# A change to a kernel

A Trainium2 kernel in raw Bass. Each change is traced through the code before it is run; then its result is given, and at the end why.

## The inputs

From the reference program:

~~~python
kernel_name = 'mk_hybrid_d1_jaxref_r4_5c9068'
~~~

The reference program's inputs, by name, type and shape:

~~~text
L0_attn_a_x: float32 [4, 1024, 256]
L0_attn_a_ln_gamma: float32 [256]
L0_attn_a_ln_beta: float32 [256]
L0_attn_a_w_qkv: float32 [256, 768]
L0_attn_a_b_qkv: float32 [768]
L0_attn_a_w_out: float32 [256, 256]
L0_attn_a_b_out: float32 [256]
L0_attn_b_Wk: float32 [64, 256]
L0_attn_b_Wv: float32 [64, 256]
L0_attn_b_Wq: float32 [64, 256]
L0_attn_b_Wo: float32 [256, 64]
L0_attn_b_ckw: float32 [64, 4]
L0_attn_b_ckb: float32 [64]
L0_attn_b_cvw: float32 [64, 4]
L0_attn_b_cvb: float32 [64]
L0_attn_b_cqw: float32 [64, 4]
L0_attn_b_cqb: float32 [64]
L0_attn_b_mW1: float32 [64, 64]
L0_attn_b_mW2: float32 [64, 64]
L0_attn_b_aW: float32 [64, 256]
L0_attn_b_ab: float32 [64]
L0_attn_b_eW: float32 [64, 256]
L0_attn_b_eb: float32 [64]
L0_attn_b_tW: float32 [64, 256]
L0_attn_b_tb: float32 [64]
L0_attn_b_norm_g: float32 [256]
L0_attn_b_gW: float32 [256, 256]
L0_attn_b_gb: float32 [256]
L0_ffn_weight: float32 [256, 256]
~~~

## The kernel

This version passes the check below. Parts that the changes do not touch are left out, as marked.

~~~python
from contextlib import ExitStack
import numpy as np
import concourse.bass as bass
from concourse import mybir
ALU = mybir.AluOpType
ACT = mybir.ActivationFunctionType
AX = mybir.AxisListType
F32 = mybir.dt.float32
BF16 = mybir.dt.bfloat16
P = 128
B, T, C = 4, 1024, 256
TOK = B * T
H, HD = 16, 16
CH = C // P
CHUNK = 512
NCH = TOK // CHUNK
TPC = CHUNK // P
NT = TOK // P
LN_EPS = 1e-5
RMS_EPS = 1e-6
class Steps:
    def __init__(self, eng, sem):
        self.eng, self.sem, self.base, self.k = eng, sem, 0, 0
    def at(self, base):
        self.base, self.k = base, 0
# ... lines 26 to 31 left out
COL_K, COL_Q, COL_V = 8, 13, 18
COL_GATE_B = 23
NCOLS = 26
# ... lines 35 to 38 left out
def moments(dve, steps, src, stats, mv, ready, passed):
    n = src.shape[1]
    for i in range(n):
        steps.did(dve.bn_stats(stats[:, i, :], src[:, i, :]))
    steps.settle()
    dve.sem_inc(passed, 1)
    for i in range(n):
        ins = dve.bn_aggr(mv[:, i, :], stats[:, i, :])
    ins.then_inc(ready, 1)
def normalise(dve, src, mv, rstd, dst, ready):
    n = src.shape[1]
# ... lines 50 to 57 stand in the diff
        col = col.unsqueeze(len(col.shape))
    return col.to_broadcast(shape)
def inverse_deviation(pool, steps, var, const, tmp, rstd, ready):
    steps.did(pool.tensor_tensor(tmp, var, scalar(const, S_LN_EPS, tmp.shape), ALU.add))
    steps.settle()
    pool.tensor_tensor(rstd, tmp, scalar(const, S_MINUS_HALF, rstd.shape), ALU.pow).then_inc(ready, 1)
def project(nc, x, w_qkv, cols, rows, const, qk_parts, v_all, xres):
    with ExitStack() as ctx:
        def sb(name, shape, dt=F32):
            return ctx.enter_context(nc.sbuf_tensor(name, shape, dt))
        sems = []
        ctx.callback(retire, nc, sems)
        def sem(name):
            sems.append(nc.alloc_semaphore("p1_" + name))
            return sems[-1]
# ... lines 73 to 76 left out
        hT = sb("hT", [P, 2, CH, CHUNK])
        res = sb("res", [P, 2, TPC, C])
        stats = sb("stats", [P, 2, TPC, 6])
        mv, rstd = sb("mv", [P, 2, TPC, 2]), sb("rstd", [P, 2, TPC])
# ... lines 81 to 83 left out
        ps_t = ctx.enter_context(nc.psum_tensor("ps_t", [P, CH, CHUNK], F32))
        ps_qk = ctx.enter_context(nc.psum_tensor("ps_qk", [P, 4, CHUNK], F32))
        ps_v = ctx.enter_context(nc.psum_tensor("ps_v", [P, 2, 2, C], F32))
        w_in, x_in = sem("weights_loaded"), [sem("x_loaded_even"), sem("x_loaded_odd")]
        y_ready, h_ready, hT_ready = sem("y_ready"), sem("h_ready"), sem("hT_ready")
        y_added, hT_turned, v_ready = sem("y_added"), sem("hT_in_psum"), sem("v_in_psum")
# ... lines 90 to 93 left out
        v_taken, own, pool_own = sem("v_taken"), sem("vector_steps"), sem("pool_steps")
        res_ready, res_out, passed = sem("res_ready"), sem("res_stored"), sem("passed")
        xres_c = xres.rearrange("(n i p) c -> n p i c", i=TPC, p=P)
        x_c = x.rearrange("(n i p) c -> n p i c", i=TPC, p=P)
        ROUNDS = NCH // 2
# ... lines 99 to 101 left out
            def load(r, s):
                sp.wait_ge(y_added, 2 * r + s)
                sp.dma_start(xin[:, s], x_c[2 * r + s]).then_inc(x_in[s], 16)
# ... lines 105 to 136 left out
            def norm_h(r, s):
                n = 2 * r + s
                dve.wait_ge(rstd_y, n + 1)
                dve.wait_ge(hT_turned, n)
                normalise(dve, y[:, s], mv[:, 1], rstd[:, 1], h[:, s], h_ready)
# ... lines 142 to 158 left out
            def step(r, s, after):
                steps.at(2 * TPC * (2 * r + s + 2))
                if after:
                    norm_x(r + 1, s)
                rests(r, s)
                if after:
                    norm_y(r + 1, s)
                values(r, s)
                if after:
                    norm_h(r + 1, s)
# ... lines 169 to 182 left out
            def deviation(r, s, k, var_ready, ready):
                n = 2 * r + s
                pool.wait_ge(var_ready, n + 1)
                steps.at(2 * n + k)
                inverse_deviation(pool, steps, mv[:, k, :, 1], const, tmp[:], rstd[:, k], ready)
# ... lines 188 to 200 left out
            def step(r, s, after):
                if after:
                    deviation(r + 1, s, 0, var_x, rstd_x)
                lows(r, s)
                if after:
                    deviation(r + 1, s, 1, var_y, rstd_y)
                    residual(r + 1, s)
# ... lines 208 to 282 left out
GH = 4
NG = B * H // GH
CG = GH * HD
QC = T // CHUNK
# ... lines 287 to 291 left out
MROW = PAIRS * HD
ROWS = MROW + 2
SLOTS = 3
# ... lines 295 to 301 stand in the diff
        def sem(name):
            return ctx.enter_context(nc.semaphore("p2_" + name))
        q_st = [sb(f"q_stack{i}", [ROWS, GH, T], BF16) for i in range(SLOTS)]
        k_st = [sb(f"k_stack{i}", [ROWS, GH, T], BF16) for i in range(SLOTS)]
        v_st = [sb(f"v_ones{i}", [P, KT, GH, 2 * HD]) for i in range(SLOTS)]
        prob = [sb(f"prob{i}", [P, GH, CHUNK]) for i in range(P_RING)]
        maxes = sb("maxes", [P, M_MMS // 2, 2])
# ... lines 309 to 315 stand in the diff
        stack_in = [sem(f"stack{i}_loaded") for i in range(SLOTS)]
        ones_set, v_set = sem("ones_set"), sem("v_placed")
        m_ready, m_taken, m_turned = sem("scores_for_max"), sem("max_taken"), sem("max_turned")
        m_in = [sem(f"max_rows_placed{i}") for i in range(QC)]
        m_stored = [sem(f"max_stored{i}") for i in range(QC)]
        neg_rows = nc.dram_tensor("neg_rows", (QC, 32, P), BF16).ap()
# ... lines 322 to 328 stand in the diff
        def _(sp):
            def load(g, slot):
                for qk, stack, part in ((0, q_st, Q_PART), (1, k_st, K_PART)):
                    src = qk_parts[qk, bass.ds(g * CG, CG)].rearrange("(h d) a t -> d a h t", d=HD)
                    for i in range(PAIRS):
                        sp.dma_start(stack[slot][i * HD:(i + 1) * HD], src[:, part[i]]).then_inc(stack_in[slot], 16)
            def place_max(g, slot, qc):
# ... lines 336 to 339 left out
                sp.dma_start(q_st[slot][MROW:ROWS, :, qc * CHUNK:(qc + 1) * CHUNK],
                             neg_rows[qc].rearrange("(a h t) q -> a h (t q)", a=2, h=GH)).then_inc(m_in[qc], 16)
# ... lines 342 to 347 stand in the diff
                        sp.wait_ge(exp_done, EXPS * g + 2)
                    load(g + 2, (u + 2) % SLOTS)
                if not first:
# ... lines 351 to 362 left out
            for g in range(3):
                group(g, g, first=g == 0)
            with sp.Fori(1, 4) as it:
                for u in range(3):
# ... lines 367 to 373 stand in the diff
            def place_v(g, slot, first=False):
                if not first:
# ... lines 376 to 394 stand in the diff
                    for kt in range(KT):
                        n = UNITS * g + KT * qc + kt
                        act.wait_ge(pv_done, n)
                        for pair in range(2):
                            act.wait_ge(s_ready, 2 * n + pair + 1)
                            act.activation(prob[(UNITS * u + KT * qc + kt) % P_RING][:, 2 * pair:2 * pair + 2], ps_s[:, pair],
                                           ACT.Exp, scale=HD ** -0.5).then_inc(exp_done, 1)
# ... lines 402 to 509 left out
HALF = 64
LO, HI = slice(0, HALF), slice(HALF, P)
MC = 128
# ... lines 513 to 519 stand in the diff
        def sem(name):
# ... lines 521 to 529 stand in the diff
        sig_e, sig_a, sig_t, relu_t, soft = (sb(n, [P, CHUNK]) for n in ("sig_e", "sig_a", "sig_t", "relu_t", "soft"))
        eta, keep = sb("eta", [P, CHUNK]), sb("keep", [P, CHUNK])
        E, fz, kT = sb("E", [P, TPC, MC]), sb("fz", [P, TPC, MC]), sb("kT", [P, TPC, HALF])
        squares = sb("squares", [P, TPC, HALF])
        ab, C_, G, aqb = ([sb(f"{k}{s}", [P, CHUNK]) for s in range(2)] for k in ("ab", "C", "G", "aqb"))
        kce, vT = [sb(f"kce{s}", [P, TPC, P]) for s in range(2)], [sb(f"vT{s}", [P, TPC, HALF]) for s in range(2)]
        small = [sb(f"small{s}", [P, TPC, 6]) for s in range(2)]
        ps_a = ctx.enter_context(nc.psum_tensor("p3_a", [P, 2, 2, C], F32))
# ... lines 538 to 629 stand in the diff
                n = 2 * r + s
# ... lines 631 to 642 stand in the diff
                n = 2 * r + s
                tiles = bass.ds(TPC * n, TPC)
                pool.wait_ge(scanned, n + 1)
                pool.wait_ge(q_dup[s], 16 * r + 16)
                pool.tensor_tensor(aqb[s][:], ab[s][:], q_c[s][:], ALU.mult)
                pool.wait_ge(kv_taken, n + 1)
                for j in range(2):
# ... lines 650 to 669 stand in the diff
            for k in range(3):
                act.activation(pre[k][0][:, 0:HALO], cols[LO, 0:HALO], ACT.Copy, scale=0.0).then_inc(halo_set, 1)
            def copy_zT(r, s):
                act.wait_ge(zT_turned, 2 * r + s + 1)
                act.activation(zT[:], ps_t[:], ACT.Copy).then_inc(zT_ready, 1)
# ... lines 675 to 688 stand in the diff
                    if j == 1:
                        act.activation(relu_t[HI], ps_p[HI, 1], ACT.Relu, bias=bias(1))
                        act.activation(dst[HI], ps_p[HI, 1], ACT.Abs, bias=bias(1)).then_inc(acts, 1)
                    else:
                        act.activation(dst[HI], ps_p[HI, j], ACT.Sigmoid, bias=bias(j)).then_inc(acts, 1)
                act.wait_ge(acts, 3 * n + 3)
                act.activation(sig_t[HI], sig_t[HI], ACT.Sigmoid).then_inc(act_own, 1)
                if s:
                    for k in range(3):
                        ins = act.activation(pre[k][1][:, 0:HALO], pre[k][0][:, CHUNK:], ACT.Copy)
# ... lines 699 to 707 stand in the diff
                act.wait_ge(mean_ready, 2 * n + 2)
# ... lines 709 to 718 stand in the diff
                act.wait_ge(own_k, TPC * n)
                kv = ps_p[:, 3].rearrange("p (k i d) -> p k i d", k=2, d=HALF)
                act.activation(vT[s][:], kv[:, 1], ACT.Copy)
# ... lines 722 to 737 stand in the diff
        @block.vector
# ... lines 739 to 798 stand in the diff
                    ins = dve.tensor_tensor_scan(E[:, i], eta[:, c], const["minus_ident"][:], 0.0, ALU.mult, ALU.add)
                scan_steps.did(ins)
                scan_steps.settle()
# ... lines 802 to 808 left out
                tiles = bass.ds(TPC * n, TPC)
# ... lines 810 to 814 left out
                dve.tensor_copy(small[s][:, :, 3:4], fz[:, :, MC - 1:]).then_inc(scanned, 1)
                dve.wait_ge(kq_ready, n + 1)
                dve.tensor_tensor(G[s][:], ps_p[:, 2], C_[s][:], ALU.mult).then_inc(g_ready, 1)
                dve.wait_ge(kv_taken, n + 1)
                dve.wait_ge(own_k, TPC * n)
                for i in range(TPC):
                    ins = dve.tensor_tensor_reduce(squares[:, i], kT[:, i], kT[:, i], 1.0, 0.0, ALU.mult, ALU.add,
                                                   small[s][:, i, SMALL_K2:SMALL_K2 + 1])
# ... lines 823 to 857 stand in the diff
                    for c in range(CH):
                        ins = pe.matmul(ps_a[:, i // 2, i % 2], src[:, c, i * P:(i + 1) * P], weights[:, c], start=c == 0, stop=c == CH - 1)
# ... lines 860 to 866 left out
            def turn_z(r, s):
                n = 2 * r + s
                pe.wait_ge(z_ready, n + 1)
                pe.wait_ge(hT_ready, n)
                turn(z, zT_turned)
# ... lines 872 to 878 stand in the diff
                pe.wait_ge(h_ready, n + 1)
                pe.wait_ge(zT_ready, n + 1)
                turn(hid, hT_turned)
            def projections(r, s):
                n = 2 * r + s
                pe.wait_ge(hT_ready, n + 1)
                pe.wait_ge(gate_ready, 2 * n)
# ... lines 886 to 892 stand in the diff
                pe.wait_ge(acts, 3 * n + 3)
                for j, sig in enumerate((sig_e, sig_a)):
                    pe.matmul(ps_p[:, j], const["mean"][HI], sig[HI], start=True, stop=True).then_inc(mean_ready, 1)
            def memory_products(r, s):
# ... lines 897 to 907 left out
                ins.then_inc(kq_ready, 1)
                for k, src in enumerate((k_c[s], v_c[s])):
                    for i in range(TPC):
# ... lines 911 to 936 stand in the diff
            return ctx.enter_context(nc.sbuf_tensor("p0_" + name, shape, dt))
        sems = []
        ctx.callback(retire, nc, sems)
        def sem(name):
            sems.append(nc.alloc_semaphore("p0_" + name))
            return sems[-1]
        wt, size, small, ones = sb("wt", [P, CH, C]), sb("size", [P, CH, C]), sb("small", [P, 8]), sb("ones", [P, P])
        ps = ctx.enter_context(nc.psum_tensor("p0_ps", [P, 1], F32))
        vec_in, w_in, made, row_sums, total, own = map(sem, ("vectors", "weight", "pool_steps", "row_sums", "total", "vector_steps"))
        block = ctx.enter_context(nc.Block())
        @block.sync
        def _(sp):
            sp.dma_start(wt[:], w["w_ffn"].rearrange("(g p) n -> p g n", p=P)).then_inc(w_in, 16)
            sp.dma_start(cols[:], w["cols"]).then_inc(vec_in, 16)
# ... lines 951 to 996 left out
def remember(nc, const, rows, w, mem, x2, hidT, out):
    with ExitStack() as ctx:
        def sb(name, shape, dt=F32):
            return ctx.enter_context(nc.sbuf_tensor("p4_" + name, shape, dt))
        def sem(name):
            return ctx.enter_context(nc.semaphore("p4_" + name))
        def two(name, shape):
            return [sb(f"{name}{s}", shape) for s in range(2)]
        kv, vT, kce, small = two("kv", [P, B, MC]), two("vT", [P, B, HALF]), two("kce", [P, B, P]), two("small", [P, B, 6])
        aqb, G, C_, ab = two("aqb", [P, B, MC]), two("G", [P, B, MC]), two("C", [P, B, MC]), two("ab", [P, B, MC])
        xr, hT = two("x", [P, B, C]), two("hT", [P, CH, B, P])
# ... lines 1008 to 1010 left out
        sgF, sgT, aT, ds, u = sb("sgF", [P, B, MC]), sb("sgT", [P, B, HALF]), sb("aT", [P, B, HALF]), sb("ds", [P, B, HALF]), sb("u", [P, B, HALF])
# ... lines 1012 to 1017 left out
        gate, gated, z, zT = sb("gate", [P, B, C]), sb("gated", [P, B, C]), sb("z", [P, B, C]), sb("zT", [P, CH, B * P])
# ... lines 1019 to 1021 left out
        stats, mv, rstd, tmp = sb("stats", [P, B, 6]), sb("mv", [P, B, 2]), sb("rstd", [P, B]), sb("tmp", [P, B])
# ... lines 1023 to 1029 left out
        z_ready, sg_ready, aF_ready, aT_ready = map(sem, ("z1_in_psum", "sigmoids_and_w2", "aF", "aT"))
        p_ready, e_ready, da_ready, pool_ready = map(sem, ("predictions_in_psum", "eF_and_eT", "da_in_psum", "mixer_slope_ace"))
        squares_a, squares_e, norm_ready, pow_ready, g_ready, st_ready, ws_ready = map(sem, (
            "a_norms", "e_norms", "gradient_norms", "inverse_norms", "gradients", "states_in_psum", "states"))
        z2_ready, sg2_ready, h_ready, ah_ready, G2_ready, hab_ready, r_ready, rF_ready = map(sem, (
            "z2_in_psum", "sigmoid_2", "h", "ah_in_psum", "G2", "h_scaled", "r_in_psum", "rF"))
        gate_ready, o_ready, ms_ready, rms_ready, gate_taken, gated_ready, x3_ready = map(sem, (
            "gate_in_psum", "out_in_psum", "mean_squares", "inverse_rms", "gate", "gate_normed", "x3"))
        y_ready, var_ready, rstd_ready, zn_ready, zT_turned, zT_ready, f_ready, x4_ready, x4_out = map(sem, (
            "y", "variance", "rstd", "z", "zT_in_psum", "zT", "ffn_in_psum", "x4", "x4_stored"))
        da_taken, passed = sem("da_taken"), sem("passed")
        NORM_STEPS, WEIGHTS = B + 4, 16 * 4
        own_n, own_s, own_p, own_a = map(sem, ("norm_steps", "stats_steps", "pool_steps", "pool_slope_steps"))
        passed_dve = sem("passed_dve")
        tok = lambda a: a.rearrange("(b c p) n -> c p b n", b=B, p=P)
# ... lines 1045 to 1167 left out
            def step(c, s, chain=True, outputs=True):
                t = 1 - s
                if chain: c1(c, s)
                if outputs: o1(c - 1, t)
                if chain: c2(c, s)
                if outputs: o2(c - 1, t)
                if chain: c3(c, s)
                if outputs:
                    gates(c - 1, t)
                    o3(c - 1, t)
                    o4(c - 1, t)
                if chain: c4(c, s)
                if outputs:
                    turn(c - 1, t)
                    ffn(c - 1, t)
# ... lines 1183 to 1219 left out
            def copy_zT(c):
                act.wait_ge(zT_turned, c + 1)
                act.activation(zT[:], ps_g[:], ACT.Copy).then_inc(zT_ready, 1)
            def step(c, s, chain=True, outputs=True):
                if chain: c1(c, s)
                if outputs: sigmoid2(c - 1)
                if chain:
                    squares(aT, 0, aT_ready, c + 1, squares_a)
                    squares(eT, 1, e_ready, 2 * c + 2, squares_e)
                if outputs:
                    r_out(c - 1)
                    mean_squares(c - 1)
                if chain: c4(c, s)
                if outputs: copy_zT(c - 1)
# ... lines 1234 to 1280 left out
            def deviation(c):
                pool.wait_ge(var_ready, c + 1)
                steps = Steps(pool, own_p)
                steps.at(2 * c + 1)
                inverse_deviation(pool, steps, mv[:, :, 1], const, tmp[:], rstd[:], rstd_ready)
            def step(c, s, chain=True, outputs=True):
                t = 1 - s
                if chain: c1(c, s)
                if outputs: scale_h(c - 1, t)
                if outputs: norm_gate(c - 1)
                if chain: c4(c)
                if outputs:
                    inverse_rms(c - 1)
                    deviation(c - 1)
# ... lines 1295 to 1301 left out
        def _(dve):
# ... lines 1303 to 1370 left out
            def add_ffn(c, s):
                for k in range(2):
                    dve.wait_ge(f_ready, 2 * c + k + 1)
                    x_k = xr[s][:, 2 * k:2 * k + 2]
                    dve.tensor_tensor(x_k, x_k, ps_o[:, k], ALU.add).then_inc(x4_ready, 1)
            def step(c, s, chain=True, outputs=True):
                t = 1 - s
                if chain: c1(c, s)
                if outputs: o1(c - 1, t)
                if chain: c2(c, s)
                if outputs:
                    o2(c - 1, t)
                    take_gate(c - 1)
                if chain: c3(c, s)
                if outputs:
                    combine(c - 1, t)
                    finish(c - 1, t)
                    add_ffn(c - 1, t)
# ... lines 1389 to 1395 left out
def build(nc, t, out):
    with ExitStack() as ctx:
        def sb(name, shape, dt=F32):
            return ctx.enter_context(nc.sbuf_tensor(name, shape, dt))
        def dram(name, shape, dt=F32):
            return nc.dram_tensor(name, shape, dt).ap()
        cols, rows = sb("cols", [P, NCOLS]), sb("rows", [P, 4, C])
        const = {"ident": sb("ident", [P, P]), "minus_ident": sb("minus_ident", [P, P]), "ident2": sb("ident2", [P, HALF]),
                 "zeros": sb("zeros", [P, MC]), "mean": sb("mean", [P, P]), "scalars": sb("scalars", [P, len(SCALARS)]),
# ... lines 1405 to 1420 stand in the diff
    attn = lambda n: inp["L0_attn_a_" + n]
    memo = lambda n: inp["L0_attn_b_" + n]
# ... lines 1423 to 1425 left out
    cols = np.zeros((P, NCOLS), np.float32)
    for v, at in ((attn("ln_gamma"), COL_GAMMA), (attn("ln_beta"), COL_BETA), (attn("b_qkv")[:2 * C], COL_BQK)):
        cols[:, at:at + v.size // P] = v.reshape(-1, P).T
    for at, n in ((COL_K, "ck"), (COL_Q, "cq"), (COL_V, "cv")):
# ... lines 1430 to 1451 left out
~~~

## The check

Each version is built for the chip and then run in the instruction-level simulator with its race detector on. The run must end, and the outputs must be finite and agree with the reference within bounds. A version can fail by a data race, a semaphore race, a deadlock, NaN or inf, wrong values, a read of memory that it has not written, or a refusal by the build. The simulator fills memory that was never written with NaN and refuses most reads of bytes that still belong to an earlier tile.

## Change 1, to the kernel above

~~~diff
--- before.py
+++ after.py
@@ -50,8 +50,8 @@
     for i in range(n):
         ins = dve.tensor_scalar(dst[:, i, :], src[:, i, :], mv[:, i, 0:1], rstd[:, i:i + 1], ALU.subtract, ALU.mult)
     ins.then_inc(ready, 1)
-SCALARS = (-0.5, LN_EPS, RMS_EPS, 1.0)
-S_MINUS_HALF, S_LN_EPS, S_RMS_EPS, S_ONE = range(4)
+SCALARS = (-0.5, LN_EPS, RMS_EPS, 1.0, -1.0)
+S_MINUS_HALF, S_LN_EPS, S_RMS_EPS, S_ONE, S_MINUS_ONE = range(5)
 def scalar(const, which, shape):
     col = const["scalars"][:, which:which + 1]
     for _ in shape[2:]:
@@ -295,7 +295,7 @@
 P_RING = 3
 M_RING = 3
 M_MMS = GH * (CHUNK // P) * (T // CHUNK)
-def attend(nc, qk_parts, v_all, oT):
+def attend(nc, const, qk_parts, v_all, oT, invT):
     with ExitStack() as ctx:
         def sb(name, shape, dt=F32):
             return ctx.enter_context(nc.sbuf_tensor(name, shape, dt))
@@ -309,7 +309,7 @@
         maxm = sb("maxm", [P, M_MMS // 2])
         neg = sb("neg_max", [P, 2, M_MMS // 2], BF16)
         negT = [sb(f"neg_maxT{i}", [P, 32], BF16) for i in range(QC)]
-        o_sb = [sb(f"o_sb{i}", [P, CHUNK]) for i in range(QC)]
+        o_sb, inv_sb = ([sb(f"{k}{i}", [P, CHUNK]) for i in range(QC)] for k in ("o_sb", "inv_sb"))
         ps_s = ctx.enter_context(nc.psum_tensor("ps_s", [P, 2, 2, CHUNK], F32))
         ps_m = ctx.enter_context(nc.psum_tensor("ps_m", [P, M_RING, CHUNK], F32))
         ps_o = ctx.enter_context(nc.psum_tensor("ps_o", [P, CHUNK], F32))
@@ -322,7 +322,8 @@
         s_ready = sem("scores_for_exp")
         exp_done, pv_done = sem("exp_done"), sem("pv_done")
         o_taken, o_out = sem("o_taken"), [sem(f"o_stored{i}") for i in range(QC)]
-        own, pool_own = sem("vector_steps"), sem("pool_steps")
+        own, inverted = sem("vector_steps"), sem("inverses")
+        inv_out = [sem(f"inverses_stored{i}") for i in range(QC)]
         EXPS, UNITS = 2 * QC * KT, QC * KT
         block = ctx.enter_context(nc.Block())
         @block.sync
@@ -342,6 +343,8 @@
             def store(g, qc):
                 sp.wait_ge(o_taken, QC * g + qc + 1)
                 sp.dma_start(oT[bass.ds(g * P, P), qc * CHUNK:(qc + 1) * CHUNK], o_sb[qc][:]).then_inc(o_out[qc], 16)
+                sp.wait_ge(inverted, QC * g + qc + 1)
+                sp.dma_start(invT[bass.ds(g * P, P), qc * CHUNK:(qc + 1) * CHUNK], inv_sb[qc][:]).then_inc(inv_out[qc], 16)
             def group(g, u, load_ahead=True, first=False, last=False):
                 if load_ahead:
                     if not first:
@@ -367,7 +370,7 @@
                     group(3 * it + u, u)
             for g in range(12, NG):
                 group(g, g % 3, load_ahead=g + 2 < NG, last=g == NG - 1)
-            for s in o_out:
+            for s in (*o_out, *inv_out):
                 sp.wait_ge(s, 16 * NG)
         @block.gpsimd
         def _(pool):
@@ -376,19 +379,32 @@
                     pool.wait_ge(pv_done, UNITS * (g - 2) + 2)
                 pool.tensor_copy(v_st[slot][:, :, :, 0:HD],
                                  v_all[:, bass.ds(g, 1)].rearrange("p g k (h d) -> p (g k) h d", d=HD)).then_inc(v_set, 1)
+            def invert(g, qc):
+                pool.wait_ge(o_taken, QC * g + qc + 1)
+                pool.wait_ge(inv_out[qc], 16 * g)
+                pool.tensor_tensor(inv_sb[qc][:], o_sb[qc][:], scalar(const, S_MINUS_ONE, [P, CHUNK]), ALU.pow).then_inc(inverted, 1)
             for i in range(SLOTS):
                 pool.memset(v_st[i][:, :, :, HD:], 1.0).then_inc(ones_set, 1)
                 place_v(i, i, first=True)
+            invert(0, 0)
             with pool.Fori(1, 5) as it:
                 for u in range(3):
-                    place_v(3 * it + u, u)
+                    g = 3 * it + u
+                    place_v(g, u)
+                    invert(g - 3, 1)
+                    invert(g - 2, 0)
             place_v(NG - 1, 0)
+            for g in range(NG - 4, NG):
+                if g > NG - 4:
+                    invert(g, 0)
+                invert(g, 1)
         @block.scalar
         def _(act):
             act.sem_inc(exp_done, 2)
             def take_o(g, qc):
                 act.wait_ge(pv_done, UNITS * g + KT * (qc + 1) + 2)
                 act.wait_ge(o_out[qc], 16 * g)
+                act.wait_ge(inverted, QC * g)
                 act.activation(o_sb[qc][:], ps_o[:], ACT.Copy).then_inc(o_taken, 1)
             def group(g, u, first=False):
                 for qc in range(QC):
@@ -513,7 +529,7 @@
 NM = T // MC
 SMALL_C, SMALL_E, SMALL_AB, SMALL_F, SMALL_THETA, SMALL_K2 = range(6)
 HALO = 3
-def mix(nc, const, cols, w, oT, xres, x2, hidT_out, mem):
+def mix(nc, const, cols, w, oT, invT, xres, x2, hidT_out, mem):
     with ExitStack() as ctx:
         def sb(name, shape, dt=F32):
             return ctx.enter_context(nc.sbuf_tensor("p3_" + name, shape, dt))
@@ -521,9 +537,10 @@
             return ctx.enter_context(nc.semaphore("p3_" + name))
         w_out, w_t, w_p = sb("w_out", [P, CH, C]), const["ternary"], sb("w_p", [P, CH, 3 * P])
         o = [sb(f"o{s}", [P, CH, CHUNK]) for s in range(2)]
-        osum = sb("osum", [P, CH, CHUNK])
-        xr = [sb(f"x{s}", [P, TPC, C]) for s in range(2)]
-        z, hid, zT, hT = sb("z", [P, TPC, C]), sb("hid", [P, TPC, C]), sb("zT", [P, CH, CHUNK]), sb("hT", [P, CH, CHUNK])
+        inv = [sb(f"inverse_sums{s}", [P, CH, CHUNK]) for s in range(2)]
+        x_in_t, x1_t, x2_t = ([sb(f"{k}{s}", [P, TPC, C]) for s in range(2)] for k in ("x_in", "x1", "x2"))
+        z, hid, zT = sb("z", [P, TPC, C]), sb("hid", [P, TPC, C]), sb("zT", [P, CH, CHUNK])
+        hT = [sb(f"hT{s}", [P, CH, CHUNK]) for s in range(2)]
         stats, mv, rstd, tmp = sb("stats", [P, 2, TPC, 6]), sb("mv", [P, 2, TPC, 2]), sb("rstd", [P, 2, TPC]), sb("tmp", [P, TPC])
         pre = [[sb(f"pre_{k}{s}", [HALF, HALO + CHUNK]) for s in range(2)] for k in "kqv"]
         k_c, v_c, q_c = ([sb(f"{k}_c{s}", [P if k == "q" else HALF, CHUNK]) for s in range(2)] for k in "kvq")
@@ -538,92 +555,82 @@
         ps_t = ctx.enter_context(nc.psum_tensor("p3_t", [P, CH, CHUNK], F32))
         ps_p = ctx.enter_context(nc.psum_tensor("p3_p", [P, 4, CHUNK], F32))
         w_in, o_in, x_in = sem("weights"), [sem("o0"), sem("o1")], [sem("x0"), sem("x1")]
-        sum_in = sem("inverse_sums_loaded")
         o_div, w_ready, var_z, rstd_z, z_ready, zT_turned, zT_ready, f_ready = map(sem, (
             "o_divided", "w_out_in_psum", "var_z", "rstd_z", "z", "zT_in_psum", "zT", "ffn_in_psum"))
-        x2_out, var_h, rstd_h, h_ready, hT_turned, hT_ready, hT_out = map(sem, (
-            "x2_stored", "var_h", "rstd_h", "hid", "hidT_in_psum", "hidT", "hidT_stored"))
+        var_h, rstd_h, h_ready, hT_turned, hT_ready = map(sem, ("var_h", "rstd_h", "hid", "hidT_in_psum", "hidT"))
+        x2_out, hT_out = [sem("x2_stored0"), sem("x2_stored1")], [sem("hidT_stored0"), sem("hidT_stored1")]
         p_ready, acts, act_own, conv, soft_ready, mean_ready, gate_ready, th_ready, th_taken, kv_ready, kv_taken = map(sem, (
             "projections_in_psum", "projection_banks_read", "activations_steps", "convolved", "softplus", "gate_means_in_psum",
             "gates", "theta_in_psum", "theta_taken", "kvT_in_psum", "kvT_taken"))
-        kq_ready, g_ready, scanned, moved, pool_own, fz_set, halo_set, pre_ready = map(sem, (
-            "kq_in_psum", "G", "scans", "kv_moved", "pool_steps", "zeros_set", "halos_set", "oldest_taps"))
-        added, own_z, own_h, own_c, own_s, own_k = map(sem, (
-            "added_to_x", "stats_z_steps", "stats_h_steps", "convolution_steps", "scan_steps", "k_norms"))
-        sums, inverse = sb("sums", [P, CHUNK]), nc.dram_tensor("inverse_sums", (B * H, T), F32).ap()
-        sums_moved, inverted = map(sem, ("sums_moved", "inverse_sums"))
+        kq_ready, g_ready, scanned, pool_own, fz_set, halo_set, pre_ready = map(sem, (
+            "kq_in_psum", "G", "scans", "pool_steps", "zeros_set", "halos_set", "oldest_taps"))
+        added_w, added_f, own_z, own_h, own_c, own_s, own_k = map(sem, (
+            "added_to_x1", "added_to_x2", "stats_z_steps", "stats_h_steps", "convolution_steps", "scan_steps", "k_norms"))
         q_dup = [sem("q_doubled0"), sem("q_doubled1")]
         mem_done = sem("pool_memory_terms")
         ln_ready = sem("ln_ready")
-        passed_sp, passed, terms_out, TERMS = sem("passed_sp"), sem("passed"), [sem("terms_stored0"), sem("terms_stored1")], 16 * 7
+        passed, terms_out, TERMS = sem("passed"), [sem("terms_stored0"), sem("terms_stored1")], 16 * 9
         ROUNDS = NCH // 2
-        o_rows = oT.rearrange("(g h two d) t -> g h two d t", h=GH, two=2, d=HD)
         tok = lambda a: a.rearrange("(n i p) c -> n p i c", i=TPC, p=P)
         block = ctx.enter_context(nc.Block())
         @block.sync
         def _(sp):
-            def load(r, s):
-                n = 2 * r + s
-                sp.wait_ge(h_ready, n)
-                sp.sem_inc(passed_sp, 1)
-                sp.wait_ge(x2_out, 16 * n)
-                for g in range(NG // B):
-                    src = oT[bass.ds((NG // B * r + g) * P, P), s * CHUNK:(s + 1) * CHUNK].rearrange(
-                        "(h two d) t -> two h d t", two=2, d=HD)[0]
-                    sp.dma_start(o[s][HALF * (g % 2):HALF * (g % 2) + HALF, g // 2], src).then_inc(o_in[s], 16)
-                sp.wait_ge(o_div, n + 1)
+            def load(r, s, first=False):
+                n = 2 * r + s
+                if not first:
+                    sp.wait_ge(added_w, 2 * n - 2)
                 for c in range(CH):
-                    src = inverse[bass.ds(H * r + H // CH * c, H // CH), s * CHUNK:(s + 1) * CHUNK]
-                    sp.dma_start(osum[:, c], src.unsqueeze(1).to_broadcast([H // CH, HD, CHUNK])).then_inc(sum_in, 16)
-                sp.dma_start(xr[s][:], tok(xres)[2 * r + s]).then_inc(x_in[s], 16)
-            def stores(r, s):
-                n = 2 * r + s
-                sp.wait_ge(hT_ready, n + 1)
-                sp.dma_start(hidT_out[r, :, :, s * CHUNK:(s + 1) * CHUNK], hT[:]).then_inc(hT_out, 16)
+                    def heads_of(rows):
+                        return rows[bass.ds((NG // B * r + 2 * c) * P, 2 * P), s * CHUNK:(s + 1) * CHUNK].rearrange(
+                            "(h two d) t -> two h d t", two=2, d=HD)
+                    sp.dma_start(o[s][:, c], heads_of(oT)[0]).then_inc(o_in[s], 16)
+                    sp.dma_start(inv[s][:, c], heads_of(invT)[1]).then_inc(o_in[s], 16)
+                sp.dma_start(x_in_t[s][:], tok(xres)[2 * r + s]).then_inc(x_in[s], 16)
+            def store_x2(r, s):
+                sp.wait_ge(added_f, 2 * (2 * r + s) + 2)
+                sp.dma_start(tok(x2)[2 * r + s], x2_t[s][:]).then_inc(x2_out[s], 16)
+            def store_hT(r, s):
+                sp.wait_ge(hT_ready, 2 * r + s + 1)
+                sp.dma_start(hidT_out[r, :, :, s * CHUNK:(s + 1) * CHUNK], hT[s][:]).then_inc(hT_out[s], 16)
+            def store_terms(r, s):
+                n = 2 * r + s
+                at, tiles = bass.ds(CHUNK * n, CHUNK), bass.ds(TPC * n, TPC)
                 sp.wait_ge(conv, 3 * n + 3)
-                at = bass.ds(CHUNK * n, CHUNK)
-                sp.dma_start(mem["kv"][LO, at], k_c[s][:]).then_inc(moved, 16)
-                sp.dma_start(mem["kv"][HI, at], v_c[s][:]).then_inc(moved, 16)
                 sp.dma_start(q_c[s][HI], q_c[s][LO]).then_inc(q_dup[s], 16)
-                tiles = bass.ds(TPC * n, TPC)
+                sp.dma_start(mem["kv"][LO, at], k_c[s][:]).then_inc(terms_out[s], 16)
+                sp.dma_start(mem["kv"][HI, at], v_c[s][:]).then_inc(terms_out[s], 16)
                 sp.wait_ge(g_ready, n + 1)
                 for name, tile in (("ab", ab), ("C", C_), ("G", G)):
                     sp.dma_start(mem[name][:, at], tile[s][:]).then_inc(terms_out[s], 16)
                 sp.wait_ge(own_k, TPC * n + TPC)
                 sp.dma_start(mem["small"][:, tiles], small[s][:]).then_inc(terms_out[s], 16)
                 sp.wait_ge(mem_done, n + 1)
-                sp.dma_start(mem["vT"][:, tiles], vT[s][:]).then_inc(terms_out[s], 16)
+                for name, tile in (("vT", vT), ("kce", kce)):
+                    sp.dma_start(mem[name][:, tiles], tile[s][:]).then_inc(terms_out[s], 16)
                 sp.dma_start(mem["aqb"][:, at], aqb[s][:]).then_inc(terms_out[s], 16)
-                sp.dma_start(mem["kce"][:, tiles], kce[s][:]).then_inc(terms_out[s], 16)
-            def store_x2(r, s):
-                sp.wait_ge(added, 4 * (2 * r + s) + 4)
-                sp.dma_start(tok(x2)[2 * r + s], xr[s][:]).then_inc(x2_out, 16)
+            load(0, 0, first=True)
             sp.dma_start(w_out[:], w["w_out"].rearrange("(g p) n -> p g n", p=P)).then_inc(w_in, 16)
+            load(0, 1, first=True)
             sp.dma_start(w_p[:], w["w_p"].rearrange("(g p) n -> p g n", p=P)).then_inc(w_in, 16)
-            sp.dma_start(sums[:], oT.rearrange("(h r) (j t) -> r h j t", r=2 * HD, j=2)[HD]).then_inc(sums_moved, 16)
-            sp.wait_ge(inverted, 1)
-            sp.dma_start(inverse.rearrange("h (j t) -> h j t", j=2), sums[:]).then_inc(sums_moved, 16)
-            sp.wait_ge(sums_moved, 32)
-            load(0, 0)
             store_x2(0, 0)
-            load(0, 1)
+            store_hT(0, 0)
             with sp.Fori(0, ROUNDS - 1) as r:
                 for s in range(2):
+                    load(r + 1, s)
                     store_x2(r + s, 1 - s)
-                    load(r + 1, s)
-                    stores(r, s)
+                    store_hT(r + s, 1 - s)
+                    store_terms(r, s)
             store_x2(ROUNDS - 1, 1)
-            stores(ROUNDS - 1, 0)
-            stores(ROUNDS - 1, 1)
-            sp.wait_ge(x2_out, 16 * NCH)
-            sp.wait_ge(hT_out, 16 * NCH)
-            sp.wait_ge(moved, 32 * NCH)
-            for stored in terms_out:
-                sp.wait_ge(stored, TERMS * ROUNDS)
+            store_hT(ROUNDS - 1, 1)
+            store_terms(ROUNDS - 1, 0)
+            store_terms(ROUNDS - 1, 1)
+            for s in range(2):
+                sp.wait_ge(x2_out[s], 16 * ROUNDS)
+                sp.wait_ge(hT_out[s], 16 * ROUNDS)
+                sp.wait_ge(terms_out[s], TERMS * ROUNDS)
         @block.gpsimd
         def _(pool):
             steps = Steps(pool, pool_own)
-            pool.sem_inc(o_div, 1)
             pool.memset(fz[LO], 0.0).then_inc(fz_set, 1)
             pool.wait_ge(fz_set, 1)
             def deviation(r, s, k, var_ready, ready):
@@ -631,12 +638,16 @@
                 pool.wait_ge(var_ready, n + 1)
                 steps.at(2 * n + k)
                 inverse_deviation(pool, steps, mv[:, k, :, 1], const, tmp[:], rstd[:, k], ready)
-            def softplus(r, s, ahead=True):
+            def divide(r, s):
+                pool.wait_ge(o_in[s], 16 * 2 * CH * (r + 1))
+                pool.tensor_tensor(o[s][:], o[s][:], inv[s][:], ALU.mult).then_inc(o_div, 1)
+            def softplus(r, s, z_ahead, h_ahead):
                 n = 2 * r + s
                 pool.wait_ge(ln_ready, n + 1)
                 pool.wait_ge(th_ready, n)
                 pool.wait_ge(mem_done, n)
-                pool.wait_ge(rstd_z, n + (2 if ahead else 1))
+                pool.wait_ge(rstd_z, n + 1 + z_ahead)
+                pool.wait_ge(rstd_h, n + 1 + h_ahead)
                 pool.tensor_tensor(soft[HI], relu_t[HI], sig_t[HI], ALU.subtract).then_inc(soft_ready, 1)
                 pool.wait_ge(soft_ready, n + 1)
             def memory_terms(r, s):
@@ -650,20 +661,25 @@
                     last = small[s][:, :, j:j + 1].to_broadcast([P, TPC, HALF])
                     ins = pool.tensor_tensor(kce[s][:, :, j * HALF:(j + 1) * HALF], kT[:], last, ALU.mult)
                 ins.then_inc(mem_done, 1)
+            def step(r, s, z_ahead=2, h_ahead=1):
+                if z_ahead > 1:
+                    divide(r + 1, s)
+                if h_ahead:
+                    deviation(r + s, 1 - s, 1, var_h, rstd_h)
+                if z_ahead > 1:
+                    deviation(r + 1, s, 0, var_z, rstd_z)
+                softplus(r, s, z_ahead, h_ahead)
+                memory_terms(r, s)
+            divide(0, 0)
+            divide(0, 1)
             deviation(0, 0, 0, var_z, rstd_z)
             deviation(0, 0, 1, var_h, rstd_h)
+            deviation(0, 1, 0, var_z, rstd_z)
             with pool.Fori(0, ROUNDS - 1) as r:
                 for s in range(2):
-                    deviation(r + s, 1 - s, 0, var_z, rstd_z)
-                    softplus(r, s)
-                    deviation(r + s, 1 - s, 1, var_h, rstd_h)
-                    memory_terms(r, s)
-            deviation(ROUNDS - 1, 1, 0, var_z, rstd_z)
-            softplus(ROUNDS - 1, 0)
-            deviation(ROUNDS - 1, 1, 1, var_h, rstd_h)
-            memory_terms(ROUNDS - 1, 0)
-            softplus(ROUNDS - 1, 1, ahead=False)
-            memory_terms(ROUNDS - 1, 1)
+                    step(r, s)
+            step(ROUNDS - 1, 0, z_ahead=1)
+            step(ROUNDS - 1, 1, z_ahead=0, h_ahead=0)
             pool.wait_ge(mem_done, NCH)
         @block.scalar
         def _(act):
@@ -675,14 +691,15 @@
             def copy_hT(r, s):
                 n = 2 * r + s
                 act.wait_ge(hT_turned, n + 1)
-                act.wait_ge(hT_out, 16 * n)
-                act.activation(hT[:], ps_t[:], ACT.Copy).then_inc(hT_ready, 1)
+                act.wait_ge(hT_out[s], 16 * r)
+                act.activation(hT[s][:], ps_t[:], ACT.Copy).then_inc(hT_ready, 1)
             def gates(r, s):
                 n = 2 * r + s
                 base = 12 * n
                 def bias(j):
                     return cols[HI, COL_GATE_B + j:COL_GATE_B + j + 1]
                 act.wait_ge(soft_ready, n)
+                act.wait_ge(terms_out[s], TERMS * r)
                 for j, (k, dst) in enumerate(((0, sig_e), (1, sig_t), (2, sig_a))):
                     act.wait_ge(p_ready, 3 * n + j + 1)
                     act.activation(pre[k][s][:, HALO:], ps_p[LO, j], ACT.Copy).then_inc(act_own, 1)
@@ -699,9 +716,9 @@
                     ins.then_inc(act_own, 1)
                 act.wait_ge(act_own, (9 * r + 4) + (5 if s else 0))
                 for k, dst, col in ((0, k_c, COL_K), (1, q_c, COL_Q), (2, v_c, COL_V)):
-                    act.wait_ge(moved, 32 * n)
                     act.activation(dst[s][LO], pre[k][s][:, 0:CHUNK], ACT.Identity, bias=cols[LO, col + 4:col + 5],
                                    scale=cols[LO, col:col + 1]).then_inc(pre_ready, 1)
+                act.activation(sig_t[HI], sig_t[HI], ACT.Ln).then_inc(ln_ready, 1)
                 act.wait_ge(scanned, n)
                 act.wait_ge(mean_ready, 2 * n + 1)
                 act.activation(eta[:], ps_p[:, 0], ACT.Copy, scale=0.9, bias=0.05).then_inc(gate_ready, 1)
@@ -709,10 +726,7 @@
                 act.activation(keep[:], ps_p[:, 1], ACT.Copy, scale=-0.1, bias=1.0).then_inc(gate_ready, 1)
             def tails(r, s):
                 n = 2 * r + s
-                tiles = bass.ds(TPC * n, TPC)
-                act.activation(sig_t[HI], sig_t[HI], ACT.Ln).then_inc(ln_ready, 1)
                 act.wait_ge(th_ready, n + 1)
-                act.wait_ge(terms_out[s], TERMS * r)
                 act.activation(small[s][:, :, SMALL_THETA], ps_p[:, 3, 0:TPC], ACT.Copy, scale=0.02).then_inc(th_taken, 1)
                 act.wait_ge(kv_ready, n + 1)
                 act.wait_ge(mem_done, n)
@@ -722,16 +736,16 @@
                 act.activation(kT[:], kv[:, 0], ACT.Copy).then_inc(kv_taken, 1)
             copy_zT(0, 0)
             copy_hT(0, 0)
+            copy_zT(0, 1)
             with act.Fori(0, ROUNDS - 1) as r:
                 for s in range(2):
                     gates(r, s)
-                    copy_zT(r + s, 1 - s)
+                    copy_hT(r + s, 1 - s)
                     tails(r, s)
-                    copy_hT(r + s, 1 - s)
+                    copy_zT(r + 1, s)
             gates(ROUNDS - 1, 0)
-            copy_zT(ROUNDS - 1, 1)
+            copy_hT(ROUNDS - 1, 1)
             tails(ROUNDS - 1, 0)
-            copy_hT(ROUNDS - 1, 1)
             gates(ROUNDS - 1, 1)
             tails(ROUNDS - 1, 1)
             act.wait_ge(kv_taken, NCH)
@@ -739,60 +753,56 @@
         def _(dve):
             norm_steps = [Steps(dve, own_z), Steps(dve, own_h)]
             conv_steps, scan_steps = Steps(dve, own_c), Steps(dve, own_s)
-            def divide(r, s):
-                n = 2 * r + s
-                dve.wait_ge(o_in[s], 16 * 4 * (r + 1))
-                dve.wait_ge(sum_in, 16 * CH * (n + 1))
-                dve.tensor_tensor(o[s][:], o[s][:], osum[:], ALU.mult).then_inc(o_div, 1)
-            def add(r, s, k0, src_ready):
-                n = 2 * r + s
+            def norm_z(r, s):
+                n = 2 * r + s
+                dve.wait_ge(x_in[s], 16 * (r + 1))
                 for k in range(2):
-                    dve.wait_ge(src_ready, 2 * n + k + 1)
-                    x_k = xr[s][:, 2 * k:2 * k + 2]
-                    dve.tensor_tensor(x_k, x_k, ps_a[:, k], ALU.add).then_inc(added, 1)
-                dve.wait_ge(added, 4 * n + k0 + 2)
-            def norm_z(r, s):
-                n = 2 * r + s
-                dve.wait_ge(x_in[s], 16 * (r + 1))
-                add(r, s, 0, w_ready)
+                    dve.wait_ge(w_ready, 2 * n + k + 1)
+                    dve.tensor_tensor(x1_t[s][:, 2 * k:2 * k + 2], x_in_t[s][:, 2 * k:2 * k + 2], ps_a[:, k], ALU.add).then_inc(added_w, 1)
+                dve.wait_ge(added_w, 2 * n + 2)
                 norm_steps[0].at(TPC * n)
-                moments(dve, norm_steps[0], xr[s], stats[:, 0], mv[:, 0], var_z, passed)
+                moments(dve, norm_steps[0], x1_t[s], stats[:, 0], mv[:, 0], var_z, passed)
             def put_z(r, s):
                 n = 2 * r + s
                 dve.wait_ge(rstd_z, n + 1)
                 dve.wait_ge(zT_turned, n)
-                normalise(dve, xr[s], mv[:, 0], rstd[:, 0], z, z_ready)
+                normalise(dve, x1_t[s], mv[:, 0], rstd[:, 0], z, z_ready)
             def norm_h(r, s):
                 n = 2 * r + s
-                add(r, s, 2, f_ready)
+                dve.wait_ge(x2_out[s], 16 * r)
+                for k in range(2):
+                    dve.wait_ge(f_ready, 2 * n + k + 1)
+                    dve.tensor_tensor(x2_t[s][:, 2 * k:2 * k + 2], x1_t[s][:, 2 * k:2 * k + 2], ps_a[:, k], ALU.add).then_inc(added_f, 1)
+                dve.wait_ge(added_f, 2 * n + 2)
                 norm_steps[1].at(TPC * n)
-                moments(dve, norm_steps[1], xr[s], stats[:, 1], mv[:, 1], var_h, passed)
+                moments(dve, norm_steps[1], x2_t[s], stats[:, 1], mv[:, 1], var_h, passed)
             def put_h(r, s):
                 n = 2 * r + s
                 dve.wait_ge(rstd_h, n + 1)
                 dve.wait_ge(hT_turned, n)
-                normalise(dve, xr[s], mv[:, 1], rstd[:, 1], hid, h_ready)
-            def convolve(r, s):
-                n = 2 * r + s
-                conv_steps.at(6 * n)
-                work = ((0, k_c, COL_K), (1, q_c, COL_Q), (2, v_c, COL_V))
-                dve.wait_ge(pre_ready, 3 * n + 3)
-                for j in (1, 2, 3):
-                    for k, dst, col in work:
+                normalise(dve, x2_t[s], mv[:, 1], rstd[:, 1], hid, h_ready)
+            def convolve(r, s, taps):
+                n = 2 * r + s
+                conv_steps.at(6 * n + (3 if taps[0] > 1 else 0))
+                if taps[0] == 1:
+                    dve.wait_ge(pre_ready, 3 * n + 3)
+                else:
+                    dve.wait_ge(own_c, 6 * n + 3)
+                for j in taps:
+                    for k, dst, col in ((0, k_c, COL_K), (1, q_c, COL_Q), (2, v_c, COL_V)):
                         ins = dve.scalar_tensor_tensor(out=dst[s][LO], in0=pre[k][s][:, j:j + CHUNK], scalar=cols[LO, col + j:col + j + 1],
                                                        in1=dst[s][LO], op0=ALU.mult, op1=ALU.add)
                         if j < 3:
                             conv_steps.did(ins)
                         else:
                             ins.then_inc(conv, 1)
-                    if j < 3:
+                    if j == 2:
                         conv_steps.settle()
             def scans(r, s):
                 n = 2 * r + s
                 scan_steps.at(2 * n)
                 dve.wait_ge(gate_ready, 2 * n + 2)
                 dve.wait_ge(mem_done, n)
-                dve.wait_ge(terms_out[s], TERMS * r)
                 for i in range(TPC):
                     c = slice(i * MC, (i + 1) * MC)
                     dve.tensor_tensor_scan(fz[HI, i], eta[HI, c], const["zeros"][HI], 1.0, ALU.mult, ALU.add)
@@ -823,35 +833,37 @@
                     ins.then_inc(own_k, 1)
             dve.wait_ge(fz_set, 1)
             dve.wait_ge(halo_set, 3)
-            dve.wait_ge(sums_moved, 16)
-            dve.reciprocal(sums[:], sums[:]).then_inc(inverted, 1)
-            for first in (divide, norm_z, put_z, norm_h, put_h):
-                first(0, 0)
-            def step(r, s, ahead=True):
-                rr, ss = r + s, 1 - s
-                if ahead:
-                    divide(rr, ss)
-                    norm_z(rr, ss)
-                convolve(r, s)
-                if ahead:
-                    put_z(rr, ss)
-                    norm_h(rr, ss)
+            def step(r, s, z_ahead=True, h_ahead=True):
+                if h_ahead:
+                    norm_h(r + s, 1 - s)
+                convolve(r, s, (1,))
+                if h_ahead:
+                    put_h(r + s, 1 - s)
+                if z_ahead:
+                    norm_z(r + 1, s)
+                convolve(r, s, (2, 3))
+                if z_ahead:
+                    put_z(r + 1, s)
                 scans(r, s)
-                if ahead:
-                    put_h(rr, ss)
+            norm_z(0, 0)
+            put_z(0, 0)
+            norm_h(0, 0)
+            put_h(0, 0)
+            norm_z(0, 1)
+            put_z(0, 1)
             with dve.Fori(0, ROUNDS - 1) as r:
                 for s in range(2):
                     step(r, s)
-            step(ROUNDS - 1, 0)
-            step(ROUNDS - 1, 1, ahead=False)
+            step(ROUNDS - 1, 0, z_ahead=False)
+            step(ROUNDS - 1, 1, z_ahead=False, h_ahead=False)
             dve.wait_ge(own_k, TPC * NCH)
         @block.tensor
         def _(pe):
             ident = const["ident"]
             def out_products(r, s):
                 n = 2 * r + s
-                pe.wait_ge(o_div, n + 2)
-                pe.wait_ge(added, 4 * n)
+                pe.wait_ge(o_div, n + 1)
+                pe.wait_ge(added_f, 2 * n)
                 token_products(o[s], w_out, w_ready)
             def token_products(src, weights, done):
                 for i in range(TPC):
@@ -872,7 +884,7 @@
             def ffn_products(r, s):
                 n = 2 * r + s
                 pe.wait_ge(zT_ready, n + 1)
-                pe.wait_ge(added, 4 * n + 2)
+                pe.wait_ge(added_w, 2 * n + 2)
                 token_products(zT, w_t, f_ready)
             def turn_h(r, s):
                 n = 2 * r + s
@@ -886,7 +898,7 @@
                 pe.wait_ge(g_ready, n)
                 for j in range(3):
                     for c in range(CH):
-                        ins = pe.matmul(ps_p[:, j], w_p[:, c, j * P:(j + 1) * P], hT[:, c], start=c == 0, stop=c == CH - 1)
+                        ins = pe.matmul(ps_p[:, j], w_p[:, c, j * P:(j + 1) * P], hT[s][:, c], start=c == 0, stop=c == CH - 1)
                     ins.then_inc(p_ready, 1)
             def gate_means(r, s):
                 n = 2 * r + s
@@ -911,26 +923,30 @@
                         ins = pe.transpose(ps_p[:, 3, (k * TPC + i) * HALF:(k * TPC + i + 1) * HALF], src[:, i * P:(i + 1) * P],
                                            ident[LO, 0:HALF])
                 ins.then_inc(kv_ready, 1)
-            def step(r, s, ahead=True):
-                rr, ss = r + s, 1 - s
+            def step(r, s, z_ahead=True, h_ahead=True):
                 projections(r, s)
-                if ahead:
-                    out_products(rr, ss)
-                    turn_z(rr, ss)
+                if h_ahead:
+                    ffn_products(r + s, 1 - s)
+                if z_ahead:
+                    out_products(r + 1, s)
                 gate_means(r, s)
-                if ahead:
-                    ffn_products(rr, ss)
+                if h_ahead:
+                    turn_h(r + s, 1 - s)
                 memory_products(r, s)
-                if ahead:
-                    turn_h(rr, ss)
+                if z_ahead:
+                    turn_z(r + 1, s)
             pe.wait_ge(w_in, 32)
-            for first in (out_products, turn_z, ffn_products, turn_h):
-                first(0, 0)
+            out_products(0, 0)
+            turn_z(0, 0)
+            ffn_products(0, 0)
+            turn_h(0, 0)
+            out_products(0, 1)
+            turn_z(0, 1)
             with pe.Fori(0, ROUNDS - 1) as r:
                 for s in range(2):
                     step(r, s)
-            step(ROUNDS - 1, 0)
-            step(ROUNDS - 1, 1, ahead=False)
+            step(ROUNDS - 1, 0, z_ahead=False)
+            step(ROUNDS - 1, 1, z_ahead=False, h_ahead=False)
 def constants(nc, const, cols, rows, w):
     with ExitStack() as ctx:
         def sb(name, shape, dt=F32):
@@ -1405,16 +1421,16 @@
                  "ab_init": sb("ab_init", [P, 1]), "ternary": sb("ternary", [P, CH, C])}
         qk_parts = dram("qk_parts", (2, B * C, PARTS, T), BF16)
         xres, x2 = dram("xres", (TOK, C)), dram("x2", (TOK, C))
-        oT = dram("oT", (NG * P, T))
+        oT, invT = dram("oT", (NG * P, T)), dram("invT", (NG * P, T))
         hidT = dram("hidT", (B, P, CH, T))
         constants(nc, const, cols, rows, t)
         with ExitStack() as attention:
             v_all = attention.enter_context(nc.sbuf_tensor("v_all", [P, NG, KT, CG], F32))
             project(nc, t["x"], t["w_qkv"], cols, rows, const, qk_parts, v_all, xres)
-            attend(nc, qk_parts, v_all, oT)
+            attend(nc, const, qk_parts, v_all, oT, invT)
         mem = {"kv": dram("m_kv", (P, TOK)), "aqb": dram("m_aqb", (P, TOK)), "C": dram("m_C", (P, TOK)), "G": dram("m_G", (P, TOK)),
                "ab": dram("m_ab", (P, TOK)), "kce": dram("m_kce", (P, NT, P)), "vT": dram("m_vT", (P, NT, HALF)), "small": dram("m_small", (P, NT, 6))}
-        mix(nc, const, cols, t, oT, xres, x2, hidT, mem)
+        mix(nc, const, cols, t, oT, invT, xres, x2, hidT, mem)
         remember(nc, const, rows, t, mem, x2, hidT, out.rearrange("b t c -> (b t) c"))
 _OUTS = [((B, T, C), "float32")]
 def lay_out(inp):
~~~

### Trace

1. Hunks in order.
- SCALARS gains -1.0 as column 4 of `const["scalars"]`.
- attend: signature takes `const` and `invT`; adds `inv_sb` (2 x 2 KiB); `pool_own` becomes `inverted`, `inv_out` is new; SP stores inverses; Pool gains `invert`; `take_o` gains a wait.
- mix buffers: `inv`, `x_in_t`/`x1_t`/`x2_t` and `hT` are doubled; `osum` and `sums` go. Semaphores: `added` splits into `added_w`/`added_f`; `x2_out` and `hT_out` go per slot; `moved`, `sum_in`, `passed_sp` go; TERMS is 144.
- mix SP: loads and stores reordered. Pool: `divide` moves here, `softplus` waits change.
- mix ACT: `Ln` and the `terms_out` wait move into `gates`, the copies are reordered. DVE: convolve is split, norms run further ahead. PE: products and turns are reordered.
- build: DRAM `invT` (NG*P, T) is passed along.

2. Is column 4 written? The tile is `[P, len(SCALARS)]`; the fill in `constants` is left out, so nothing is concluded against it. `scalar(const, S_MINUS_ONE, [P, CHUNK])` adds no dimensions and broadcasts a `[P,1]` column. The Pool operands are SBUF fp32, and Pool `pow` already serves `inverse_deviation`.

3. Could the inverse be NaN or inf? Each head has 32 rows: 16 outputs and 16 sums from the ones columns. Sums are positive. Output rows may be negative, but a power of -1 is a reciprocal, finite unless an entry is exactly zero. mix reads only index `[1]`, the sum rows.

4. Order of `invert`, NG=16: (0,0); g=3 gives (0,1),(1,0); g=4 gives (1,1),(2,0); g=14 gives (11,1),(12,0); the tail gives (12,1),(13,0) to (15,1). Each occurs once, so `inverted` = 2g+qc+1 matches SP. `take_o(g,qc)` waits `inverted` >= 2g, which covers (g-1,qc), so `o_sb` is not overwritten under Pool. `inv_out[qc]` >= 16g protects `inv_sb`.

5. Can this wait loop on itself? `take_o(1,0)` needs `inverted` 2, so `invert(0,1)`, behind `place_v(3)` with `pv_done` >= 16+2. That is group 0 complete, the same value `take_o(0,1)` needs. `take_o(2,0)` needs (1,1), behind `place_v(4)` at group 1 complete. The SP lines that call `store` are partly left out; the printed waits close no cycle.

6. Load shapes in mix. `heads_of` takes 256 rows from (4r+2c)*128: h=8, two=2, d=16; `[0]` is 8x16x512 = 128x512, matching `o[s][:, c]`. The old loop put groups 2c and 2c+1 in halves of column c, so the mapping is equal. `inv` uses the paired sum rows. Four DMAs add 64 to `o_in[s]`; `divide` waits 16*2*CH*(r+1) = 64(r+1).

7. Slot reuse on load n: `added_w` >= 2n-2. For n=2 that is 2, both adds of tile 0, so `x_in_t[0]` is read, and those adds waited `w_ready` from matmuls that read `o[0]` after `divide`. For n=7 it is 12 = tile 5 complete. Closed.

8. `ps_a`: PE runs out0, ffn0, out1, then ffn(n+1), out(n+2) in step n. out(n+2) waits `added_f` >= 2n+4, the adds of tile n+1; ffn(n+1) waits `added_w` >= 2n+4, the adds of out(n+1). Each use waits for the last read, so no bank is shared.

9. `ps_t`: the order is z0, h0, z1, h1, z2. turn_z(n) waits `hT_ready` n, turn_h(n) waits `zT_ready` n+1. ACT copies in order z0, h0, z1, then h(n+1), z(n+2): same order. `zT` is single: copy n+2 follows turn_z(n+2), issued after ffn(n+1) on PE, where the Trainium skill states that matmuls complete in program order. `hT[s]` is protected by `hT_out[s]` >= 16r and by projections(n-2) preceding turn_h(n).

10. `x1_t[s]` is rewritten by norm_z(n+2) in DVE step n; its last reader norm_h(n) comes before that, and DVE waits `added_f` >= 2n+2 right after those reads. `x2_t[s]` waits `x2_out[s]` >= 16r, exactly the r earlier stores. RAW edges wait `added_w` and `added_f` at 2n+2.

11. The removed `terms_out` waits in `scans` and `tails`: is the WAR now open? `gates(n)` waits `terms_out[s]` >= TERMS*r before incrementing `pre_ready`; `convolve` waits `pre_ready` 3n+3 and precedes `scans`, so `ab`, `C_`, `G` and `small` follow it. Pool follows `scanned`. The removed `moved` wait is covered too, since both kv stores now count in `terms_out`: 2+3+1+2+1 = 9, so 144. `q_dup` is consumed by Pool before `mem_done`, and SP waits `mem_done` before the last terms. `pre[k][s]` rewrite at n follows `conv` of n-2 by the same chain.

12. Convolve split: tap 1 makes three `own_c` increments from 6n. Taps 2,3 first wait 6n+3, tap 2 makes three more and settles at 6n+6. `Ln` sits after `act_own` >= 9r+4 or 9r+9, which includes the Sigmoid it reads; the next write of `sig_t` waits `soft_ready`.

13. Pool deviations: bases 0 (z0), 1 (h0), 2 (z1), then 2n+3 (h(n+1)) and 2n+4 (z(n+2)); consecutive, ending at 15. `softplus` waits `rstd_z` n+3 and `rstd_h` n+2 in the loop; at n=6 both are 8, at n=7 both are 8. All are reached.

14. Deadlock trace, middle step n: PE projections(n), ffn(n+1); DVE norm_h(n+1); Pool h(n+1); DVE tap 1, which needs only the pre-gate part of `gates(n)`, then put_h(n+1); PE out(n+2), with `o_div` n+3 from Pool's first line; DVE norm_z(n+2); Pool z(n+2); DVE taps and put_z; PE gate_means lets ACT finish `gates`; turn_h, copy_hT, Pool softplus, memory products, tails. SP issued load(n+2) before store_terms(n), so `divide(n+2)` is not behind `mem_done` n+1. The prologue has the same order on all engines. The inner waits of memory products are left out, but what precedes them needs nothing later.

15. Final counts: x2 stores n=0..7 once, 64 per slot; hT 64; terms 576. From one round to the next, each DMA semaphore's issue comes after a wait for the earlier full count, and within a round the waits name the total, so no partial counts mix.

16. No fault was found. The riskiest access is the DVE write of `small`, `ab`, `C_` and `G` without its own wait, closed by `act.wait_ge(terms_out[s], TERMS * r)` ahead of `pre_ready`. Remaining doubt lies in the left-out scalar fill and the SP group body. The forecast is a pass.

Verdict before the run: it passes the check (chance of passing: 80 in 100).

### Result

The version passed the check.

## Why change 1 passed

A near version deadlocked:

~~~text
DeadlockException: Deadlock detected!
simulate(): machine quiescent with 7 timeline(s) still parked — deadlock:
  Core 0: ACT waits for PL, PL waits for ACT.
  The program has branches, so an instruction said to be still to come may never run.
  Core 0: ACT is stuck at I-2316 (Activation, kernel.py:408): p2_inverses (Sem119) is 25 and must be >= 26. PL I-1675 (TensorTensor, kernel.py:385) would add 1, but comes 1 instruction after I-1674, where PL is stuck; 4 more instructions would add to it.
[cut]
~~~

From that version to this one:

~~~diff
--- before.py
+++ after.py
@@ -395,6 +395,6 @@
                     invert(g - 2, 0)
             place_v(NG - 1, 0)
-            for g in range(NG - 3, NG):
-                if g > NG - 3:
+            for g in range(NG - 4, NG):
+                if g > NG - 4:
                     invert(g, 0)
                 invert(g, 1)
~~~

The most fragile point is the chain by which Pool inverts every `o_sb` tile exactly once. `invert(g, qc)` waits for `o_taken` at 2g + qc + 1. `take_o` waits for `inverted` at 2g before it writes `o_sb[qc]`.

The peeled `invert(0, 0)` and the loop's twelve groups (g = 3 to 14) give 1 + 24 = 25 increments, the last from `invert(12, 0)`. The tail must start at (12, 1), which `for g in range(NG - 4, NG)` with `if g > NG - 4` does. Its seven calls bring the total to 32.

The near version began at `NG - 3`, so (12, 1) and (13, 0) were never issued. Its first tail call, `invert(13, 1)`, needs `o_taken` 28. `take_o(13, 0)`, which would raise the count from 26 to 27, needs `inverted` 26. This fits the message: `p2_inverses` is 25 and must be 26, with one blocked add plus four more, the five calls of the short tail. The message does not print which wait holds PL at I-1674; it is likely this one.

The rule comes from the code: where a wait on a running count stands for one particular producer call, it holds only if every producer call up to that one is issued, in the consumer's order. The simulator passed the full version; a chip run is not run.

The trace in hindsight. Step 4 decided it: it enumerated the calls across peel, loop and tail, found the tail starting at (12,1), and tied `inverted` at 2g to the reuse of `o_sb`. Step 5 checked the early trips for a cycle.

Rechecked: 18 for `pv_done`, 64 for `o_in`, nine term stores making 144 and 576, and deviation bases ending at 15.

Steps 2, 5 and 14 left open the scalar fill in `constants`, the SP group body and the inner waits of the memory products. The passing run settles those doubts for the simulator.

To carry over. When a producer loop is shifted and peeled against a consumer that waits on a running count, list the (group, chunk) pairs from prologue, loop and tail, and check that the first tail pair directly follows the last loop pair.
